# Spreading the expert-weight preparation of the finish phase over the prologue and the first batch

A Trainium2 kernel in raw Bass, reviewed for correctness before it was run.

## The reference

~~~python
import numpy as np
import jax
import jax.numpy as jnp
def _softmax(x, axis=-1):
    return jax.nn.softmax(x, axis=axis)
def _gelu(x):
    return jax.nn.gelu(x, approximate=True)
def _silu(x):
    return jax.nn.silu(x)
def _sigmoid(x):
    return jax.nn.sigmoid(x)
def _layernorm(x, axis=-1, eps=1e-05):
    m = jnp.mean(x, axis=axis, keepdims=True)
    v = jnp.var(x, axis=axis, keepdims=True)
    return (x - m) / jnp.sqrt(v + eps)
def _scatter_add(tgt, idx, src, axis=0):
    return tgt.at[idx].add(src)
def _segment_sum(src, seg, n):
    return jax.ops.segment_sum(src, seg, n)
kernel_name = 'mk_seq_preln_d1_jaxref_r4_22fa54'
def setup_inputs(seed: int=0):
    np.random.seed(seed)
    _w = jnp.asarray
    def _L0_attn_setup():
        import math
        import jax, jax.numpy as jnp
        import numpy as np
        B, S, D_MODEL, H = (2, 512, 256, 16)
        HEAD_DIM = D_MODEL // H
        NUM_BUCKETS = 32
        MAX_DISTANCE = 128
        SCALING = HEAD_DIM ** (-0.5)
        def _relative_position_bucket(relative_position, num_buckets=NUM_BUCKETS, max_distance=MAX_DISTANCE):
            num_buckets = num_buckets // 2
            relative_buckets = (relative_position > 0).astype(jnp.int32) * num_buckets
            relative_position = jnp.abs(relative_position)
            max_exact = num_buckets // 2
            is_small = relative_position < max_exact
            rp_f = jnp.maximum(relative_position, 1).astype(jnp.float32)
            rel_if_large = max_exact + (jnp.log(rp_f / max_exact) / math.log(max_distance / max_exact) * (num_buckets - max_exact)).astype(jnp.int32)
            rel_if_large = jnp.minimum(rel_if_large, num_buckets - 1)
            relative_buckets = relative_buckets + jnp.where(is_small, relative_position, rel_if_large)
            return relative_buckets
        def compute_bias(rel_emb, q_len, k_len):
            context_position = jnp.arange(q_len)[:, None]
            memory_position = jnp.arange(k_len)[None, :]
            relative_position = memory_position - context_position
            buckets = _relative_position_bucket(relative_position)
            values = rel_emb[buckets]
            return jnp.transpose(values, (2, 0, 1))[None]
        key = jax.random.key(seed)
        ks = jax.random.split(key, 6)
        inp = {'hidden_states': jax.random.normal(ks[0], (B, S, D_MODEL), jnp.float32), 'Wq': jax.random.normal(ks[1], (D_MODEL, D_MODEL), jnp.float32) * D_MODEL ** (-0.5), 'Wk': jax.random.normal(ks[2], (D_MODEL, D_MODEL), jnp.float32) * D_MODEL ** (-0.5), 'Wv': jax.random.normal(ks[3], (D_MODEL, D_MODEL), jnp.float32) * D_MODEL ** (-0.5), 'Wo': jax.random.normal(ks[4], (D_MODEL, D_MODEL), jnp.float32) * D_MODEL ** (-0.5), 'rel_emb': jax.random.normal(ks[5], (NUM_BUCKETS, H), jnp.float32)}
        return inp
    _L0_attn_in = _L0_attn_setup()
    def _L0_ffn_setup():
        import jax, jax.numpy as jnp
        import numpy as np
        DIM = 256
        HID = 256
        N_ROUTED = 7
        N_SHARED = 1
        TOP_K = 2
        B, S = (4, 512)
        key = jax.random.key(seed)
        ks = jax.random.split(key, 8)
        sc = 0.02
        return {'x': jax.random.normal(ks[0], (B, S, DIM), jnp.float32), 'gate_w': jax.random.normal(ks[1], (N_ROUTED, DIM), jnp.float32) * sc, 'expert_bias': jnp.zeros((N_ROUTED,), jnp.float32), 'sw1': jax.random.normal(ks[2], (DIM, HID), jnp.float32) * sc, 'sb1': jnp.zeros((HID,), jnp.float32), 'sw2': jax.random.normal(ks[3], (HID, DIM), jnp.float32) * sc, 'sb2': jnp.zeros((DIM,), jnp.float32), 'rw1': jax.random.normal(ks[4], (N_ROUTED, DIM, HID), jnp.float32) * sc, 'rb1': jnp.zeros((N_ROUTED, HID), jnp.float32), 'rw2': jax.random.normal(ks[5], (N_ROUTED, HID, DIM), jnp.float32) * sc, 'rb2': jnp.zeros((N_ROUTED, DIM), jnp.float32)}
    _L0_ffn_in = _L0_ffn_setup()
    _d = {'L0_attn_hidden_states': _L0_attn_in['hidden_states'], 'L0_attn_Wq': _L0_attn_in['Wq'], 'L0_attn_Wk': _L0_attn_in['Wk'], 'L0_attn_Wv': _L0_attn_in['Wv'], 'L0_attn_Wo': _L0_attn_in['Wo'], 'L0_attn_rel_emb': _L0_attn_in['rel_emb'], 'L0_ffn_gate_w': _L0_ffn_in['gate_w'], 'L0_ffn_expert_bias': _L0_ffn_in['expert_bias'], 'L0_ffn_sw1': _L0_ffn_in['sw1'], 'L0_ffn_sb1': _L0_ffn_in['sb1'], 'L0_ffn_sw2': _L0_ffn_in['sw2'], 'L0_ffn_sb2': _L0_ffn_in['sb2'], 'L0_ffn_rw1': _L0_ffn_in['rw1'], 'L0_ffn_rb1': _L0_ffn_in['rb1'], 'L0_ffn_rw2': _L0_ffn_in['rw2'], 'L0_ffn_rb2': _L0_ffn_in['rb2']}
    _x0 = _d['L0_attn_hidden_states']
    _d['L0_attn_hidden_states'] = jax.random.normal(jax.random.fold_in(jax.random.key(seed), 1), (8, 512, 256), dtype=_x0.dtype)
    del _x0
    return _d
def reference(L0_attn_hidden_states, L0_attn_Wq, L0_attn_Wk, L0_attn_Wv, L0_attn_Wo, L0_attn_rel_emb, L0_ffn_gate_w, L0_ffn_expert_bias, L0_ffn_sw1, L0_ffn_sb1, L0_ffn_sw2, L0_ffn_sb2, L0_ffn_rw1, L0_ffn_rb1, L0_ffn_rw2, L0_ffn_rb2):
    def _L0_attn_ref(hidden_states, Wq, Wk, Wv, Wo, rel_emb):
        import math
        import jax, jax.numpy as jnp
        import numpy as np
        B, S, D_MODEL, H = (2, 512, 256, 16)
        HEAD_DIM = D_MODEL // H
        NUM_BUCKETS = 32
        MAX_DISTANCE = 128
        SCALING = HEAD_DIM ** (-0.5)
        def _relative_position_bucket(relative_position, num_buckets=NUM_BUCKETS, max_distance=MAX_DISTANCE):
            num_buckets = num_buckets // 2
            relative_buckets = (relative_position > 0).astype(jnp.int32) * num_buckets
            relative_position = jnp.abs(relative_position)
            max_exact = num_buckets // 2
            is_small = relative_position < max_exact
            rp_f = jnp.maximum(relative_position, 1).astype(jnp.float32)
            rel_if_large = max_exact + (jnp.log(rp_f / max_exact) / math.log(max_distance / max_exact) * (num_buckets - max_exact)).astype(jnp.int32)
            rel_if_large = jnp.minimum(rel_if_large, num_buckets - 1)
            relative_buckets = relative_buckets + jnp.where(is_small, relative_position, rel_if_large)
            return relative_buckets
        def compute_bias(rel_emb, q_len, k_len):
            context_position = jnp.arange(q_len)[:, None]
            memory_position = jnp.arange(k_len)[None, :]
            relative_position = memory_position - context_position
            buckets = _relative_position_bucket(relative_position)
            values = rel_emb[buckets]
            return jnp.transpose(values, (2, 0, 1))[None]
        b, s, _ = hidden_states.shape
        def shape(x):
            return x.reshape(b, s, H, HEAD_DIM).transpose(0, 2, 1, 3)
        q = shape(hidden_states @ Wq.T)
        k = shape(hidden_states @ Wk.T)
        v = shape(hidden_states @ Wv.T)
        position_bias = compute_bias(rel_emb, s, s)
        scores = jnp.einsum('bhqd,bhkd->bhqk', q, k) * SCALING + position_bias
        attn = jax.nn.softmax(scores, axis=-1)
        ctx = jnp.einsum('bhqk,bhkd->bhqd', attn, v)
        ctx = ctx.transpose(0, 2, 1, 3).reshape(b, s, D_MODEL)
        return ctx @ Wo.T
    def _L0_ffn_ref(x, gate_w, expert_bias, sw1, sb1, sw2, sb2, rw1, rb1, rw2, rb2):
        import jax, jax.numpy as jnp
        import numpy as np
        DIM = 256
        HID = 256
        N_ROUTED = 7
        N_SHARED = 1
        TOP_K = 2
        B, S = (4, 512)
        b, s, d = x.shape
        xf = x.reshape(-1, d)
        sh = jax.nn.gelu(xf @ sw1 + sb1, approximate=False) @ sw2 + sb2
        sh = sh / N_SHARED
        logits = xf @ gate_w.T + jax.lax.stop_gradient(expert_bias)
        topv, topi = jax.lax.top_k(logits, TOP_K)
        w = jax.nn.softmax(topv, axis=-1)
        combine = jnp.sum(jax.nn.one_hot(topi, N_ROUTED, dtype=xf.dtype) * w[..., None], axis=1)
        h = jax.nn.gelu(jnp.einsum('td,edh->eth', xf, rw1) + rb1[:, None, :], approximate=False)
        out_e = jnp.einsum('eth,ehd->etd', h, rw2) + rb2[:, None, :]
        routed = jnp.einsum('te,etd->td', combine, out_e)
        return (sh + routed).reshape(b, s, d)
    x = L0_attn_hidden_states
    x = x + _L0_attn_ref(_layernorm(x, axis=-1), L0_attn_Wq, L0_attn_Wk, L0_attn_Wv, L0_attn_Wo, L0_attn_rel_emb)
    x = x + _L0_ffn_ref(_layernorm(x, axis=-1), L0_ffn_gate_w, L0_ffn_expert_bias, L0_ffn_sw1, L0_ffn_sb1, L0_ffn_sw2, L0_ffn_sb2, L0_ffn_rw1, L0_ffn_rb1, L0_ffn_rw2, L0_ffn_rb2)
    return x
_drawn_inputs = setup_inputs
def setup_inputs(seed=0):
    import zlib
    import numpy as np
    out = dict(_drawn_inputs(seed))
    spreads = {'L0_ffn_expert_bias': (0.0, 0.1),
     'L0_ffn_sb1': (0.0, 0.511),
     'L0_ffn_sb2': (0.0, 0.1),
     'L0_ffn_rb1': (0.0, 0.641),
     'L0_ffn_rb2': (0.0, 0.1)}
    factors = {}
    for name, (base, spread) in spreads.items():
        noise = np.random.default_rng([zlib.crc32(name.encode()), seed]).standard_normal(out[name].shape)
        drawn = base * np.exp(spread * noise) if base else spread * noise
        out[name] = jnp.asarray(drawn.astype(out[name].dtype))
    for name, factor in factors.items():
        out[name] = (out[name] * factor).astype(out[name].dtype)
    return out
~~~

## The kernel before

This version passed the check below.

Parts that the change does not touch are left out, as marked.

~~~python
from contextlib import ExitStack
import concourse.bass as bass
from concourse import mybir
F32 = mybir.dt.float32
F32R = mybir.dt.float32r
BF16 = mybir.dt.bfloat16
U32 = mybir.dt.uint32
ALU = mybir.AluOpType
ACT = mybir.ActivationFunctionType
P = 128
B, S, D = 8, 512, 256
H, DH = 16, 16
TT = S // P
MC = D // P
HG, HPG = 4, 4
NI = HG * B
QUADS = NI // 4
SCALE = DH ** -0.5
NB = 32
FAR = 91
NE = 8
NR = 7
HID = 256
EPS = 1e-5
BIG = 3.0e38
VLEN = 1024
TW = 896
BW = 2 * (FAR - 1) + P
KQ = 64
KM = 3
KF = 8
KS = KQ + KM + KF
RING = 4
WS = 4
BY_VECTOR = (2, 5, 6, 9, 13, 14)
ORDER = (slice(None, None, -1), slice(None))
HL = ((0, 0), (0, 1), (1, 0))
# ... lines 38 to 41 left out
DW = B // 2 * H * S // P
# ... lines 43 to 50 left out
def layer_kernel(nc, x, wqT, wkT, wvT, woT, rel_emb, gateT, expert_bias, w1, b1, w2, b2,
# ... lines 52 to 54 left out
    def dram(name, shape, dt):
        return nc.dram_tensor(name, shape, dt).ap()
# ... lines 57 to 65 left out
    with top:
        def mk(ctx):
            return (lambda n, s, d: ctx.enter_context(nc.sbuf_tensor(n, s, d)),
                    lambda n, s, d: ctx.enter_context(nc.psum_tensor(n, s, d)),
                    lambda n: ctx.enter_context(nc.semaphore(n)))
# ... lines 71 to 155 left out
def project(nc, mk, g):
# ... lines 157 to 159 left out
    with ExitStack() as ctx:
# ... lines 161 to 176 left out
        NEAR_FIRST = 2
        w_loaded, w_hi, w_lo = sem("w_loaded"), sem("w_hi"), sem("w_lo")
        x_loaded = [sem("x_loaded0"), sem("x_loaded1")]
        half_set = sem("half_set")
# ... lines 181 to 194 left out
        with nc.Block() as block:
            @block.sync
            def _(sp):
# ... lines 198 to 230 left out
                with sp.Fori(1, B // 2 - 1) as i:
                    for par in range(2):
                        slot(2 * i + par, par, i, True)
                slot(B - 2, 0, 3, False)
                for m in range(4):
                    wait_apart(sp, passed, qk_out[m], 16 * (B - 2))
                wait_apart(sp, passed, v_out, 16 * (B - 2))
                loads["step"](sp, 0, 0)
                slot(B - 1, 1, 3, False)
                for j in range(NEAR_FIRST, HPG):
                    loads["near"](sp, 0, j)
# ... lines 242 to 258 left out
            def _(dve):
                def weights_lo():
                    for n in range(3):
                        dve.wait_ge(w_hi, n + 1)
                        dve.tensor_tensor(w_p[:, 1, n], w_f[:, n], w_p[:, 0, n], ALU.subtract).then_inc(w_lo, 1)
                def bias():
                    dve.wait_ge(bias_hi, 1)
# ... lines 266 to 295 left out
                def slot(b, par, i, one, two):
                    for m in range(4):
                        if m == 2 and one:
                            normalise(b + 1, 1 - par, False)
                        dve.wait_ge(qk_hi, 4 * b + m + 1)
                        dve.scalar_tensor_tensor(out=qk[:, m, 1], in0=pQ[:, m % 2, ORDER[m // 2]], scalar=SCALE if m < 2 else 1.0,
# ... lines 302 to 307 left out
                normalise(0, 0, True)
                weights_lo()
                normalised_lo(0, 0)
                bias()
# ... lines 312 to 314 left out
                with dve.Fori(1, B // 2 - 1) as i:
                    for par in range(2):
                        slot(2 * i + par, par, i, True, True)
                slot(B - 2, 0, 3, True, False)
                slot(B - 1, 1, 3, False, False)
            @block.scalar
            def _(act):
                def normalised_hi(b, par):
                    for c in range(MC):
                        act.wait_ge(xT_mm, 2 * b + c + 1)
                        act.activation(xT[:, par, 0, c], pT[:, c], ACT.Copy).then_inc(hiT, 1)
                def slot(b, par, one, first=False):
                    for m in range(4):
                        act.wait_ge(qk_mm, 4 * b + m + 1)
# ... lines 329 to 357 left out
                slot(B - 2, 0, True)
                slot(B - 1, 1, False)
            @block.tensor
            def _(pe):
                def turn(b, par, first=False):
                    pe.wait_ge(xh_done, 4 * b + 4)
                    if not first:
                        pe.wait_ge(loT, 2 * b)
                    for c in range(MC):
                        for t in range(TT):
                            ins = pe.transpose(pT[:, c, P * t:P * t + P], xh[:, t, P * c:P * c + P], ident[:])
                        ins.then_inc(xT_mm, 1)
                def slot(b, par, one, first=False):
                    pe.wait_ge(loT, 2 * b + 2)
                    for m in range(4):
# ... lines 373 to 399 left out
                turn(0, 0, True)
                pe.wait_ge(w_lo, 3)
                slot(0, 0, True, True)
                slot(1, 1, True)
# ... lines 404 to 406 left out
                slot(B - 2, 0, True)
                slot(B - 1, 1, False)
def load_weights(sp, g, k):
    w = (g["w1"], g["w2"])[k % 2][k // 2]
# ... lines 411 to 418 left out
def attend(nc, mk, g):
# ... lines 420 to 425 left out
    with ExitStack() as ctx:
# ... lines 427 to 445 left out
        PLACES = [*range(TURN1 + 1), "pair 1", *range(TURN1 + 1, TURN0 + 1), "pair 0", *range(TURN0 + 1, 16)]
        BANK = {what: k % 3 for k, what in enumerate(PLACES)}
        HELD = {what: PLACES[k - 3] for k, what in enumerate(PLACES)}
# ... lines 449 to 454 left out
        with nc.Block() as block:
            @block.sync
            def _(sp):
# ... lines 458 to 465 left out
                def store_ctx(quad, r, par):
                    sp.dma_start(ctx_dram[4 * (quad % 2) + r, quad // 2], ctx_sb[:, par]).then_inc(c_out[par], 16)
                def slot(s, u, quad, first=False, load=True):
                    if not (first and u < 2):
                        wait_apart(sp, passed, evac, s - 1)
# ... lines 471 to 499 left out
                for u in range(4):
                    slot(NI - 4 + u, u, QUADS - 1, load=False)
                    if u == 1:
                        for par in range(2):
# ... lines 504 to 514 left out
            def _(pool):
# ... lines 516 to 518 left out
                wait_apart(pool, passed, ones_set, 2)
                def split(m, pair):
                    wait_apart(pool, passed, max_done, MAX0 + 16 * m + 8 * pair + 8)
                    wait_apart(pool, passed, turned, TURNED0 + 2 * m + pair - 1)
# ... lines 523 to 531 left out
                with pool.Fori(0, QUADS) as i:
                    for u in range(4):
                        m = 4 * i + u
                        split(m, 0)
                        split(m, 1)
                        wait_apart(pool, passed, v_ld[u], 16 * (i + 1))
                        wait_apart(pool, passed, pv_done, PV0 + 4 * m - 4)
# ... lines 539 to 541 left out
            def _(dve):
# ... lines 543 to 556 left out
                def add_band(n, u, quad, r):
# ... lines 558 to 563 left out
                    dve.tensor_tensor(pE[:, t, a:z], pE[:, t, a:z], bandV[:, j, lead:lead + z - a],
                                      ALU.add).then_inc(biased, 1)
                def slot(n, u, quad, last=False):
                    for r in range(16):
                        ahead, unit = divmod(16 + r + LEAD, 16)
# ... lines 569 to 585 left out
            def _(act):
                def copy_max(m, pair, first=False):
                    act.wait_ge(turned, TURNED0 + 2 * m + pair + 1)
                    if not first:
                        act.wait_ge(m_ld[pair], 32 * m)
                    act.activation(mrow[:, pair], pS[0:2 * KM, BANK[f"pair {pair}"]], ACT.Copy).then_inc(m_copied, 1)
                def send_max(m, pair, r):
                    act.wait_ge(m_copied, 2 * m + pair + 1)
                    for jj in range(2):
                        act.dma_start(raw(q_st[KQ:KQ + KM, r, 2 * pair + jj]), raw(mrow[KM * jj:KM * jj + KM, pair])
                                      ).then_inc(m_ld[pair], 16)
                def slot(n, u, quad, first=False, last=False):
                    for r in range(16):
                        if r == 0 and not (first and u < 2):
# ... lines 600 to 634 left out
            def _(pe):
# ... lines 636 to 662 left out
                def exponents(n, r, j, t, quad, u, first):
# ... lines 664 to 672 left out
                    if 4 * j + t not in BY_VECTOR:
                        a, z = band(t)
                        lead = a - band_start(t)
                        for part in range(2):
                            ins = pe.matmul(pE[:, t, a:z], ident_r[:], bandT[:, j, part, lead:lead + z - a],
                                            start=False, stop=part == 1, skip_group_check=True)
                    ins.then_inc(e_mm, 1)
                def values(n, par, t, first=False):
                    if t == 0:
                        pe.wait_ge(exp_done, 16 * n + 16)
# ... lines 683 to 688 left out
                    ins.then_inc(pv_done, 1)
                def slot(n, u, quad, first=False, last=False):
                    for r in range(16):
                        j, t = r // 4, r % 4
# ... lines 693 to 711 left out
                for u in range(4):
                    slot(NI - 4 + u, u, QUADS - 1, last=True)
                for t in range(TT):
                    values(NI - 1, 1, t)
def finish(nc, mk, g):
    passed, ident = g["passed"], g["ident"]
    ctx_dram, rden_dram = g["ctx_dram"], g["rden_dram"]
    wst, x1, wo_f, ga_f, eb, b1s, b2s = (g[n] for n in ("wst", "x1", "wo_f", "ga_f", "eb", "b1s", "b2s"))
    cn, rb = g["cn"], g["rb"]
    wst_ld, x_ld, small_ld = g["wst_ld"], g["x_ld"], g["small_ld"]
    with ExitStack() as ctx:
        sb, ps, sem = mk(ctx)
        wo_p = sb("wo_p", [P, 2, MC, D], F32R)
        ga_p = sb("ga_p", [P, 2, MC, NR], F32R)
        w1p = sb("w1p", [P, NE, 2, MC, HID], F32R)
        w2p = sb("w2p", [P, NE, 2, MC, D], F32R)
        den = sb("den_late", [P, DW], F32)
        cT = sb("cT", [P, 2, MC, S], F32R)
        stats = sb("stats2", [P, TT, 6], F32)
        mv = sb("mv2", [P, TT, 2], F32)
        half = sb("half2", [P, TT], F32)
        rtmp = sb("rtmp2", [P, 2, TT], F32)
        rstd = sb("rstd2", [P, TT], F32)
        xh = sb("xh2", [P, TT, D], F32)
        x2T = sb("x2T", [P, 2, MC, 2, S], F32R)
        lgT = sb("lgT", [NE, S], F32)
        logits = sb("logits", [P, TT, NE], F32)
        top = sb("top8", [P, TT, 8], F32)
        where = sb("where8", [P, TT, 8], U32)
        at = sb("at", [P, TT, 2], F32)
        number = sb("number", [P, NE], F32)
        gap, ex, w_sum, w_one, w_two = (sb(k, [P, TT], F32) for k in ("gap", "ex", "w_sum", "w_one", "w_two"))
        first_pick = sb("first_pick", [P, TT, NE], F32)
        second_pick = sb("second_pick", [P, TT, NE], F32)
        combine = sb("combine", [P, 2, TT, NE], F32)
        cTs = sb("cTs", [NE, S], F32)
        h_f = sb("h_f", [P, 2, 2, S], F32)
        h_p = sb("h_p", [P, 2, 2, 2, S], F32R)
        pU = ps("pU", [P, 2, 2, S], F32)
        pD = ps("pD", [P, 2, 2, D], F32)
        pX = ps("pX", [P, 2, S], F32)
        names = ("den_ld den_inv w_hi w_lo small_hi small_lo half_set2 lg_set numbered c_ready c_hi "
                 "c_lo wo_mm x1_add st2 var2 chain2 rstd2d xh2d xT2_mm xT2_hi xT2_lo g_mm g_copied gT_mm lg_done "
                 "gap_done ex_done chosen u_mm h_done h_hi h_lo d_mm acc c_turn cT_done").split()
        s = {n: sem(n) for n in names}
        st = [sem("out_st0"), sem("out_st1")]
        CH = 18
        def pairs(eng, batch):
            for par in range(2):
                batch(par, par, 0, par == 0, False)
            with eng.Fori(1, B // 2 - 1) as i:
                for par in range(2):
                    batch(2 * i + par, par, i, False, False)
            for par in range(2):
                batch(B - 2 + par, par, B // 2 - 1, False, par == 1)
        with nc.Block() as block:
            @block.sync
            def _(sp):
                for par in range(2):
                    wait_apart(sp, passed, g["c_out"][par], 16 * NI // 2)
                sp.dma_start(den[:], den_rows(ctx_dram, 2 * DH * S, DW, 1, DH * S)).then_inc(s["den_ld"], 16)
                for k in range(4, 2 * NE):
                    if k >= WS:
                        wait_apart(sp, passed, s["w_lo"], k - WS + 1)
                    load_weights(sp, g, k)
                wait_apart(sp, passed, s["c_lo"], 2)
                load_context(sp, g, 1)
                wait_apart(sp, passed, s["den_inv"], 1)
                sp.dma_start(den_rows(rden_dram, S, DW, 1), den[:]).then_inc(g["rden_out"][1], 16)
                wait_apart(sp, passed, g["rden_out"][1], 16)
                def batch(b, par, i, first, last):
                    if not (isinstance(b, int) and b >= B - 2):
                        wait_apart(sp, passed, s["c_lo"], 2 * b + 4)
                        load_context(sp, g, b + 2)
                    wait_apart(sp, passed, s["acc"], 32 * b + 32)
                    sp.dma_start(g["out_t"][b], x1[:, par]).then_inc(st[par], 16)
                    if not (isinstance(b, int) and b >= B - 2):
                        wait_apart(sp, passed, st[par], 16 * (i + 1))
                        sp.dma_start(x1[:, par], g["x_t"][b + 2]).then_inc(x_ld[par], 16)
                pairs(sp, batch)
                for par in range(2):
                    wait_apart(sp, passed, st[par], 8 * B)
            @block.gpsimd
            def _(pool):
                pool.memset(half[:], -0.5).then_inc(s["half_set2"], 1)
                pool.memset(lgT[:], -BIG).then_inc(s["lg_set"], 1)
                for e in range(NE):
                    pool.memset(number[:, e:e + 1], float(e)).then_inc(s["numbered"], 1)
                wait_apart(pool, passed, s["half_set2"], 1)
                def inverse_deviation(b):
                    wait_apart(pool, passed, s["var2"], 4 * b + 4)
                    _, ins = rsqrt_steps(pool, passed, mv, half[:], rstd[:], rtmp, s["chain2"], 5 * b)
                    ins.then_inc(s["rstd2d"], 1)
                inverse_deviation(0)
                with pool.Fori(1, B) as b:
                    inverse_deviation(b)
            @block.vector
            def _(dve):
                def weights_lo(k):
                    dve.wait_ge(s["w_hi"], k + 1)
                    dve.tensor_tensor((w1p, w2p)[k % 2][:, k // 2, 1], wst[:, k % WS], (w1p, w2p)[k % 2][:, k // 2, 0],
                                      ALU.subtract).then_inc(s["w_lo"], 1)
                def context(b):
                    dve.wait_ge(g["cn_ld"], 16 * 2 * MC * (b + 1))
                    dve.tensor_tensor(cn[:], cn[:], rb[:], ALU.mult).then_inc(s["c_ready"], 1)
                def context_lo(b):
                    for c in range(MC):
                        dve.wait_ge(s["c_hi"], 2 * b + c + 1)
                        dve.tensor_tensor(cT[:, 1, c], cn[:, c], cT[:, 0, c], ALU.subtract).then_inc(s["c_lo"], 1)
                def residual(b, par, i):
                    dve.wait_ge(x_ld[par], 16 * (i + 1))
                    for t2 in range(2):
                        dve.wait_ge(s["wo_mm"], 2 * b + t2 + 1)
                        dve.tensor_tensor(x1[:, par, 2 * t2:2 * t2 + 2], pX[:, t2].rearrange("p (u d) -> p u d", u=2),
                                          x1[:, par, 2 * t2:2 * t2 + 2], ALU.add).then_inc(s["x1_add"], 1)
                    wait_apart(dve, passed, s["x1_add"], 2 * b + 2)
                    for t in range(TT):
                        dve.bn_stats(stats[:, t], x1[:, par, t]).then_inc(s["st2"], 1)
                    for t in range(TT):
                        wait_apart(dve, passed, s["st2"], 4 * b + t + 1)
                        dve.bn_aggr(mv[:, t], stats[:, t]).then_inc(s["var2"], 1)
                def normalise(b, par):
                    dve.wait_ge(s["rstd2d"], b + 1)
                    for t in range(TT):
                        dve.tensor_scalar(xh[:, t], x1[:, par, t], mv[:, t, 0:1], rstd[:, t:t + 1],
                                          ALU.subtract, ALU.mult).then_inc(s["xh2d"], 1)
                def lows(b, par):
                    for c in range(MC):
                        dve.wait_ge(s["xT2_hi"], 2 * b + c + 1)
                        dve.tensor_tensor(x2T[:, par, c, 1], pX[:, c], x2T[:, par, c, 0], ALU.subtract).then_inc(s["xT2_lo"], 1)
                def gate(b):
                    dve.wait_ge(s["g_mm"], b + 1)
                    dve.tensor_scalar(lgT[0:NR], pX[0:NR, 0], eb[:, 0:1], None, ALU.add).then_inc(s["g_copied"], 1)
                def choose(b, par):
                    count = CH * b
                    def link(ins):
                        nonlocal count
                        ins.then_inc(s["chosen"], 1)
                        count = count + 1
                        wait_apart(dve, passed, s["chosen"], count)
                    def spread(t):
                        return t.unsqueeze(2).to_broadcast([P, TT, NE])
                    numbers = number[:].unsqueeze(1).to_broadcast([P, TT, NE])
                    dve.wait_ge(s["gT_mm"], b + 1)
                    dve.tensor_copy(logits[:], pX[:, 1, 0:TT * NE].rearrange("p (t e) -> p t e", t=TT)).then_inc(s["lg_done"], 1)
                    wait_apart(dve, passed, s["lg_done"], b + 1)
                    for t in range(TT):
                        dve.max(top[:, t], logits[:, t]).then_inc(s["chosen"], 1)
                    count = count + TT
                    wait_apart(dve, passed, s["chosen"], count)
                    dve.tensor_tensor(gap[:], top[:, :, 1], top[:, :, 0], ALU.subtract).then_inc(s["gap_done"], 1)
                    for t in range(TT):
                        dve.max_index(where[:, t], top[:, t], logits[:, t]).then_inc(s["chosen"], 1)
                    count = count + TT
                    wait_apart(dve, passed, s["chosen"], count)
                    link(dve.tensor_copy(at[:], where[:, :, 0:2]))
                    link(dve.tensor_tensor(first_pick[:], numbers, spread(at[:, :, 0]), ALU.is_equal))
                    link(dve.tensor_tensor(second_pick[:], numbers, spread(at[:, :, 1]), ALU.is_equal))
                    dve.wait_ge(s["ex_done"], b + 1)
                    link(dve.tensor_scalar(w_sum[:], ex[:], 1.0, None, ALU.add))
                    link(dve.reciprocal(w_one[:], w_sum[:]))
                    link(dve.tensor_tensor(w_two[:], ex[:], w_one[:], ALU.mult))
                    link(dve.tensor_tensor(first_pick[:], first_pick[:], spread(w_one[:]), ALU.mult))
                    link(dve.tensor_tensor(second_pick[:], second_pick[:], spread(w_two[:]), ALU.mult))
                    link(dve.tensor_tensor(combine[:, par], first_pick[:], second_pick[:], ALU.add))
                    link(dve.memset(combine[:, par, :, NR:NE], 1.0))
                def mix(b, par, i, stage):
                    if stage == 0:
                        context(b)
                    if stage == 1:
                        context_lo(b)
                    if stage == 3:
                        residual(b, par, i)
                    if stage == 4:
                        normalise(b, par)
                    if stage == 5:
                        lows(b, par)
                    if stage == 6:
                        gate(b)
                    if stage == 7:
                        choose(b, par)
                def low(n, e):
                    for m in range(2):
                        dve.wait_ge(s["h_hi"], 2 * n + m + 1)
                        dve.tensor_tensor(h_p[:, e % 2, 1, m], h_f[:, e % 2, m], h_p[:, e % 2, 0, m],
                                          ALU.subtract).then_inc(s["h_lo"], 1)
                def add(b, par, e, first):
                    n = NE * b + e
                    for t in range(TT):
                        if t % 2 == 0:
                            dve.wait_ge(s["d_mm"], 2 * n + t // 2 + 1)
                        row = x1[:, par, t]
                        if not (first and e == 0):
                            dve.wait_ge(s["acc"], 4 * n + t - 3)
                        dve.scalar_tensor_tensor(out=row, in0=pD[:, t // 2, t % 2], scalar=combine[:, par, t, e:e + 1],
                                                 in1=row, op0=ALU.mult, op1=ALU.add).then_inc(s["acc"], 1)
                def batch(b, par, i, first, last):
                    for e in range(NE):
                        if not (last and e == NE - 1):
                            low(NE * b + e + 1, (e + 1) % NE)
                        add(b, par, e, first)
                        if not last:
                            mix(b + 1, 1 - par, i + par, e)
                dve.wait_ge(s["lg_set"], 1)
                dve.wait_ge(s["numbered"], NE)
                for stage in range(NE):
                    mix(0, 0, 0, stage)
                    if stage == 0:
                        dve.wait_ge(s["small_hi"], 1)
                        dve.tensor_tensor(wo_p[:, 1], wo_f[:], wo_p[:, 0], ALU.subtract).then_inc(s["small_lo"], 1)
                    if stage == 1:
                        dve.wait_ge(s["small_hi"], 2)
                        dve.tensor_tensor(ga_p[:, 1], ga_f[:], ga_p[:, 0], ALU.subtract).then_inc(s["small_lo"], 1)
                        dve.wait_ge(s["den_ld"], 16)
                        dve.reciprocal(den[:], den[:]).then_inc(s["den_inv"], 1)
                    for k in range(2 * stage, 2 * stage + 2):
                        weights_lo(k)
                low(0, 0)
                pairs(dve, batch)
            @block.scalar
            def _(act):
                def weights_hi(k):
                    act.wait_ge(wst_ld[k % WS], 16 * (k // WS + 1))
                    act.activation((w1p, w2p)[k % 2][:, k // 2, 0], wst[:, k % WS], ACT.Copy).then_inc(s["w_hi"], 1)
                def mix(b, par, stage):
                    if stage == 0:
                        act.wait_ge(s["c_ready"], b + 1)
                        if not (isinstance(b, int) and b == 0):
                            act.wait_ge(s["wo_mm"], 2 * b)
                        for c in range(MC):
                            act.activation(cT[:, 0, c], cn[:, c], ACT.Copy).then_inc(s["c_hi"], 1)
                    if stage == 5:
                        for c in range(MC):
                            act.wait_ge(s["xT2_mm"], 2 * b + c + 1)
                            act.activation(x2T[:, par, c, 0], pX[:, c], ACT.Copy).then_inc(s["xT2_hi"], 1)
                    if stage == 7:
                        act.wait_ge(s["gap_done"], b + 1)
                        act.activation(ex[:], gap[:], ACT.Exp).then_inc(s["ex_done"], 1)
                def hidden(n, e, first):
                    for m in range(2):
                        act.wait_ge(s["u_mm"], 2 * n + m + 1)
                        if not first:
                            act.wait_ge(s["h_lo"], 2 * n + m - 3)
                        act.activation(h_f[:, e % 2, m], pU[:, e % 2, m], ACT.Gelu, bias=b1s[:, e, m:m + 1]).then_inc(s["h_done"], 1)
                        if not first:
                            act.wait_ge(s["d_mm"], 2 * n - 2)
                        act.activation(h_p[:, e % 2, 0, m], pU[:, e % 2, m], ACT.Gelu, bias=b1s[:, e, m:m + 1]).then_inc(s["h_hi"], 1)
                def batch(b, par, i, first, last):
                    for e in range(NE):
                        if not (last and e == NE - 1):
                            hidden(NE * b + e + 1, (e + 1) % NE, first and e == 0)
                        if e == 1:
                            act.wait_ge(s["c_turn"], b + 1)
                            act.activation(cTs[:], pX[0:NE, 1], ACT.Copy).then_inc(s["cT_done"], 1)
                        if not last:
                            mix(b + 1, 1 - par, e)
                act.wait_ge(small_ld, 80)
                act.activation(wo_p[:, 0], wo_f[:], ACT.Copy).then_inc(s["small_hi"], 1)
                act.activation(ga_p[:, 0], ga_f[:], ACT.Copy).then_inc(s["small_hi"], 1)
                for stage in range(NE):
                    mix(0, 0, stage)
                    for k in range(2 * stage, 2 * stage + 2):
                        weights_hi(k)
                hidden(0, 0, True)
                pairs(act, batch)
            @block.tensor
            def _(pe):
                def mix(b, par, stage):
                    again = not (isinstance(b, int) and b == 0)
                    if stage == 2:
                        pe.wait_ge(s["c_lo"], 2 * b + 2)
                        if again:
                            pe.wait_ge(s["cT_done"], b)
                        for t2 in range(2):
                            for u in range(2):
                                t = 2 * t2 + u
                                for k, (c, (a, z)) in enumerate((c, hl) for c in range(MC) for hl in HL):
                                    ins = pe.matmul(pX[:, t2, D * u:D * u + D], cT[:, a, c, P * t:P * t + P], wo_p[:, z, c],
                                                    start=k == 0, stop=k == 5)
                            ins.then_inc(s["wo_mm"], 1)
                    if stage == 5:
                        pe.wait_ge(s["xh2d"], 4 * b + 4)
                        for c in range(MC):
                            for t in range(TT):
                                ins = pe.transpose(pX[:, c, P * t:P * t + P], xh[:, t, P * c:P * c + P], ident[:])
                            ins.then_inc(s["xT2_mm"], 1)
                    if stage == 6:
                        pe.wait_ge(s["xT2_lo"], 2 * b + 2)
                        for k, (c, (a, z)) in enumerate((c, hl) for c in range(MC) for hl in HL):
                            ins = pe.matmul(pX[0:NR, 0], ga_p[:, a, c], x2T[:, par, c, z], start=k == 0, stop=k == 5)
                        ins.then_inc(s["g_mm"], 1)
                    if stage == 7:
                        wait_apart(pe, passed, s["g_copied"], b + 1)
                        for t in range(TT):
                            ins = pe.transpose(pX[:, 1, NE * t:NE * t + NE], lgT[:, P * t:P * t + P], ident[0:NE, 0:NE])
                        ins.then_inc(s["gT_mm"], 1)
                def up(b, par, e, first=False):
                    n = NE * b + e
                    for m in range(2):
                        if not first:
                            pe.wait_ge(s["h_hi"], 2 * n + m - 3)
                        for k, (c, (a, z)) in enumerate((c, hl) for c in range(MC) for hl in HL):
                            ins = pe.matmul(pU[:, e % 2, m], w1p[:, e, a, c, P * m:P * m + P], x2T[:, par, c, z],
                                            start=k == 0, stop=k == 5)
                        ins.then_inc(s["u_mm"], 1)
                def down(b, e, first):
                    n = NE * b + e
                    pe.wait_ge(s["h_lo"], 2 * n + 2)
                    for t2 in range(2):
                        if not first:
                            pe.wait_ge(s["acc"], 4 * n + 2 * t2 - 2)
                        for u in range(2):
                            t = 2 * t2 + u
                            if e == NE - 1:
                                pe.matmul(pD[:, t2, u], cTs[:, P * t:P * t + P], b2s[:], start=True, stop=False)
                            for k, (m, (a, z)) in enumerate((m, hl) for m in range(2) for hl in HL):
                                ins = pe.matmul(pD[:, t2, u], h_p[:, e % 2, a, m, P * t:P * t + P], w2p[:, e, z, m],
                                                start=k == 0 and e < NE - 1, stop=k == 5)
                        ins.then_inc(s["d_mm"], 1)
                def batch(b, par, i, first, last):
                    for e in range(NE):
                        if e < NE - 1:
                            up(b, par, e + 1, first and e == 0)
                        elif not last:
                            up(b + 1, 1 - par, 0)
                        if e == 0:
                            pe.wait_ge(s["chosen"], CH * b + CH)
                            for t in range(TT):
                                ins = pe.transpose(pX[0:NE, 1, P * t:P * t + P], combine[:, par, t], ident[:])
                            ins.then_inc(s["c_turn"], 1)
                        if not last:
                            mix(b + 1, 1 - par, e)
                        if e == NE - 1:
                            pe.wait_ge(s["cT_done"], b + 1)
                        down(b, e, first and e == 0)
                pe.wait_ge(s["small_lo"], 2)
                for stage in range(NE):
                    mix(0, 0, stage)
                pe.wait_ge(s["w_lo"], 2 * NE)
                up(0, 0, 0, True)
                pairs(pe, batch)
def bucket_tables():
    import math
    import numpy as np
    def bucket(d):
        n = np.abs(d)
        f = np.maximum(n, 1).astype(np.float32)
        far = 8 + (np.log(f / np.float32(8)) / np.float32(math.log(16)) * np.float32(8)).astype(np.int32)
        return (d > 0) * 16 + np.where(n < 8, n, np.minimum(far, 15))
    def hot(b, used):
        t = np.zeros((NB, b.size), np.float32)
        t[b.ravel()[used.ravel()], np.arange(b.size)[used.ravel()]] = 1
        return t
    y = np.arange(VLEN)
    used = y < 2 * S - 1
    d = y - (S - 1)
    near = hot(bucket(np.where(used, d, 0)), used)
    far_b, far_u = np.zeros((TT, S), np.int64), np.zeros((TT, S), bool)
    q = np.arange(S)
    for kt in range(TT):
        a, z = band(kt)
        far_b[kt] = np.where(q < a, bucket(np.array(-S)), bucket(np.array(S)))
        far_u[kt] = (q < a) | (q >= z)
    rows = np.zeros((KM + KF, S), np.float32)
    rows[:KM] = 1
    for k in range(KF):
        rows[KM + k, P * (k % TT):P * (k % TT) + P] = 1
    return near, hot(far_b, far_u), rows
def kernel(**inputs):
    import numpy as np
    import concourse.bacc as bacc
    from concourse.bass_utils import run_bass_kernel_spmd
    def a(name):
        return np.asarray(inputs["L0_" + name])
    near, far, rows = bucket_tables()
    args = {
        "x": a("attn_hidden_states"),
        "wqT": a("attn_Wq").T, "wkT": a("attn_Wk").T, "wvT": a("attn_Wv").T, "woT": a("attn_Wo").T,
        "rel_emb": a("attn_rel_emb"), "gateT": a("ffn_gate_w").T, "expert_bias": a("ffn_expert_bias"),
        "w1": np.concatenate([a("ffn_rw1"), a("ffn_sw1")[None]]),
        "b1": np.concatenate([a("ffn_rb1"), a("ffn_sb1")[None]]).reshape(NE, 2, P).transpose(2, 0, 1),
        "w2": np.concatenate([a("ffn_rw2"), a("ffn_sw2")[None]]),
        "b2": np.concatenate([a("ffn_rb2"), a("ffn_sb2")[None]]),
        "by_distance": near, "far_table": far, "key_rows": rows,
    }
    nc = bacc.Bacc("TRN2", target_bir_lowering=False, num_devices=1)
    arrays, aps = {}, {}
    for name, v in args.items():
        v = np.ascontiguousarray(v)
        arrays["in_" + name] = v
        aps[name] = nc.dram_tensor("in_" + name, v.shape, mybir.dt.from_np(v.dtype), kind="ExternalInput").ap()
    out = nc.dram_tensor("out_0", (B, S, D), F32, kind="ExternalOutput").ap()
    layer_kernel(nc, out=out, **aps)
    r = run_bass_kernel_spmd(nc, [arrays], core_ids=[0])
    return r.results[0]["out_0"]
~~~

## The change

The finish phase splits each expert weight matrix into a high and a low F32R part, and it used to do so for all sixteen matrices before the first expert matmul. This version prepares the first eight matrices in the prologue, one per stage, and the other eight in pairs during the first four expert steps of batch 0. The tensor engine now waits for each matrix just before its first use instead of waiting once for all sixteen. The aim is to start the expert matmuls earlier and to overlap the remaining weight loads with them.

~~~diff
--- before.py
+++ after.py
@@ -908,8 +908,11 @@
                 def batch(b, par, i, first, last):
                     for e in range(NE):
                         if not (last and e == NE - 1):
                             low(NE * b + e + 1, (e + 1) % NE)
+                        if first and e < NE // 2:
+                            weights_lo(NE + 2 * e)
+                            weights_lo(NE + 2 * e + 1)
                         add(b, par, e, first)
                         if not last:
                             mix(b + 1, 1 - par, i + par, e)
                 dve.wait_ge(s["lg_set"], 1)
@@ -923,10 +926,9 @@
                         dve.wait_ge(s["small_hi"], 2)
                         dve.tensor_tensor(ga_p[:, 1], ga_f[:], ga_p[:, 0], ALU.subtract).then_inc(s["small_lo"], 1)
                         dve.wait_ge(s["den_ld"], 16)
                         dve.reciprocal(den[:], den[:]).then_inc(s["den_inv"], 1)
-                    for k in range(2 * stage, 2 * stage + 2):
-                        weights_lo(k)
+                    weights_lo(stage)
                 low(0, 0)
                 pairs(dve, batch)
             @block.scalar
             def _(act):
@@ -959,8 +961,11 @@
                 def batch(b, par, i, first, last):
                     for e in range(NE):
                         if not (last and e == NE - 1):
                             hidden(NE * b + e + 1, (e + 1) % NE, first and e == 0)
+                        if first and e < NE // 2:
+                            weights_hi(NE + 2 * e)
+                            weights_hi(NE + 2 * e + 1)
                         if e == 1:
                             act.wait_ge(s["c_turn"], b + 1)
                             act.activation(cTs[:], pX[0:NE, 1], ACT.Copy).then_inc(s["cT_done"], 1)
                         if not last:
@@ -969,10 +974,9 @@
                 act.activation(wo_p[:, 0], wo_f[:], ACT.Copy).then_inc(s["small_hi"], 1)
                 act.activation(ga_p[:, 0], ga_f[:], ACT.Copy).then_inc(s["small_hi"], 1)
                 for stage in range(NE):
                     mix(0, 0, stage)
-                    for k in range(2 * stage, 2 * stage + 2):
-                        weights_hi(k)
+                    weights_hi(stage)
                 hidden(0, 0, True)
                 pairs(act, batch)
             @block.tensor
             def _(pe):
@@ -1004,20 +1008,24 @@
                         wait_apart(pe, passed, s["g_copied"], b + 1)
                         for t in range(TT):
                             ins = pe.transpose(pX[:, 1, NE * t:NE * t + NE], lgT[:, P * t:P * t + P], ident[0:NE, 0:NE])
                         ins.then_inc(s["gT_mm"], 1)
-                def up(b, par, e, first=False):
+                def up(b, par, e, first=False, split=False):
                     n = NE * b + e
+                    if split:
+                        pe.wait_ge(s["w_lo"], 2 * e + 1)
                     for m in range(2):
                         if not first:
                             pe.wait_ge(s["h_hi"], 2 * n + m - 3)
                         for k, (c, (a, z)) in enumerate((c, hl) for c in range(MC) for hl in HL):
                             ins = pe.matmul(pU[:, e % 2, m], w1p[:, e, a, c, P * m:P * m + P], x2T[:, par, c, z],
                                             start=k == 0, stop=k == 5)
                         ins.then_inc(s["u_mm"], 1)
-                def down(b, e, first):
+                def down(b, e, first, split):
                     n = NE * b + e
                     pe.wait_ge(s["h_lo"], 2 * n + 2)
+                    if split:
+                        pe.wait_ge(s["w_lo"], 2 * e + 2)
                     for t2 in range(2):
                         if not first:
                             pe.wait_ge(s["acc"], 4 * n + 2 * t2 - 2)
                         for u in range(2):
@@ -1030,9 +1038,9 @@
                         ins.then_inc(s["d_mm"], 1)
                 def batch(b, par, i, first, last):
                     for e in range(NE):
                         if e < NE - 1:
-                            up(b, par, e + 1, first and e == 0)
+                            up(b, par, e + 1, first and e == 0, first)
                         elif not last:
                             up(b + 1, 1 - par, 0)
                         if e == 0:
                             pe.wait_ge(s["chosen"], CH * b + CH)
@@ -1042,14 +1050,13 @@
                         if not last:
                             mix(b + 1, 1 - par, e)
                         if e == NE - 1:
                             pe.wait_ge(s["cT_done"], b + 1)
-                        down(b, e, first and e == 0)
+                        down(b, e, first and e == 0, first)
                 pe.wait_ge(s["small_lo"], 2)
                 for stage in range(NE):
                     mix(0, 0, stage)
-                pe.wait_ge(s["w_lo"], 2 * NE)
-                up(0, 0, 0, True)
+                up(0, 0, 0, True, True)
                 pairs(pe, batch)
 def bucket_tables():
     import math
     import numpy as np
~~~

## The check

The check is the build for the chip, then a run in the instruction-level simulator with its race detector on. The run must end, and the outputs must be finite and agree with the reference within bounds. The ways it can end:

A. it passes
B. a data race: two accesses to the same memory (SBUF, PSUM or DRAM) that nothing orders, a PSUM bank conflict among them
C. a semaphore race: a wait that different increments can meet, or an increment or clear that is not ordered with a wait and can change what the wait sees
D. deadlock or hang: instructions wait on each other for ever, whether the build finds the cycle, the simulator stops, or the run times out
E. NaN or inf turns up in an output or on the way
F. wrong values: finite, but they differ from the reference by more than the check allows
G. a read of memory that was never written or still holds another tile's data, or an access out of bounds
H. the build refuses the kernel: no space, an operand or instruction that the hardware rules do not allow, or a check of the builder such as low-precision accumulation
I. the chip stops the program with an error

## The review, before the run

**Weight counts.** The prologue runs `weights_hi(stage)` and `weights_lo(stage)` for k = 0..7. Batch 0 adds `NE + 2 * e` and `NE + 2 * e + 1` for e = 0..3, so k = 8..15. Each k is done once, in order, on both engines. `first` is true only for b = 0 in `pairs`, so no `Fori` trip repeats the work. `w_lo` is 8 after the prologue, 10 after e = 0, and 12 only after e = 1.

**Weights against matmuls.** `up` reads `w1p[:, e]`, which is k = 2e, and waits for `2 * e + 1`. `down` reads `w2p[:, e]`, which is k = 2e+1, and waits for `2 * e + 2`. Both waits are exact. Later batches need none, because PE has already seen 16 by `down(0, 7)`.

**Staging slots.** A load of k into `wst[:, k % WS]` waits for `w_lo` >= k - 3, so the earlier holder has been read by both engines. `weights_hi` waits for `16 * (k // WS + 1)`, which matches. This is safe against overwrite.

**Prologue.** Loads k = 4..11 need `w_lo` of at most 8, which the prologue reaches. `den_ld` is issued ahead of the load loop, and `small_lo` still arrives at stages 0 and 1. No cycle here.

**PSUM and numerics.** The banks of `pU`, `pD` and `pX` keep their previous waits. The arithmetic, shapes and dtypes are unchanged. The added work touches only `wst`, `w1p` and `w2p`.

**The sync queue.** This deserves the least trust, because the change leaves its order as it was. In program order it runs `for k in range(4, 2 * NE)` with `wait_apart(sp, passed, s["w_lo"], k - WS + 1)`. Only after that loop does it reach `wait_apart(sp, passed, s["c_lo"], 2)` and `load_context(sp, g, 1)`. The load of k = 14 needs `w_lo` = 11 and that of k = 15 needs 12. The context load for batch 1 therefore sits behind `w_lo` = 12.

Vector's side of batch 0, e = 0:
- `low(1, 1)` can run: PE's `up(0, 0, 1)` needs `w_lo` >= 3, and ACT's `hidden` follows it.
- `weights_lo(8)` and `weights_lo(9)` can run: their loads needed `w_lo` of 5 and 6. `w_lo` becomes 10.
- `add(0, 0, 0)` can run: `down(0, 0)` needs `h_lo` 2 and `w_lo` 2.
- `mix(1, 1, 0, 0)` calls `context(1)`, which waits on `cn_ld` for `16 * 2 * MC * (b + 1)` = 128. Batch 0's context supplies 64, and the rest comes from `load_context(sp, g, 1)`.

Sync can issue k = 12 and k = 13 with `w_lo` at 9 and 10, then stops at k = 14 waiting for 11. The eleventh increment is `weights_lo(10)`, which vector issues at e = 1, after `context(1)`. Vector waits for sync's context load while sync waits for vector's next weight subtraction.

No other engine can break this. ACT stops in its own stage 0 on `c_ready` >= 2. PE runs on to e = 2 and stops in `mix` stage 2 on `c_lo` >= 4. Pool waits for `var2` of batch 1. Nothing else increments `w_lo`.

The body of `load_context` is not shown. However, `cn` is a single buffer, and batch 1's load is guarded by `c_lo` >= 2, so it cannot have been issued earlier without overwriting batch 0's context. The Trainium skill's "Trainium Architecture — The Big Picture" gives each engine its own instruction stream and program counter, so a later instruction in the sync stream cannot overtake the blocked wait.

The old version escaped because all sixteen `weights_lo` calls preceded batch 0. Sync then always cleared its loop before vector asked for the second context. Issuing the batch 1 context load before the loads of k = 14 and 15 would remove this cycle.

A 1%, B 1%, C 1%, D 95%, E 0.5%, F 0.5%, G 0.5%, H 0.3%, I 0.2%.

Forecast: D

## The result

The version deadlocked.

~~~text
DeadlockException: Deadlock detected!
simulate(): machine quiescent with 10 timeline(s) still parked — deadlock:
  core 0 I-5693: parked on SemWait { wait: SyncWait { sync_type: semaphore, id: 188, ant_name: Some("w_lo"), wait_mode: sem_ge_imm, wait_value: Some(11), wait_reg: None }, receive_overhead_ns: 0 }
  core 0 I-5870: parked on SemWait { wait: SyncWait { sync_type: semaphore, id: 200, ant_name: Some("var2"), wait_mode: sem_ge_reg, wait_value: None, wait_reg: Some("Pool_tmp_5867") }, receive_overhead_ns: 8 }
  core 0 I-6016: parked on SemWait { wait: SyncWait { sync_type: semaphore, id: 101, ant_name: Some("cn_ld"), wait_mode: sem_ge_imm, wait_value: Some(128), wait_reg: None }, receive_overhead_ns: 7 }
  core 0 I-6018: parked on DeviceAcquire { device: Engine { engine: DVE, component: WAIT_STAGE }, role: OTHER, parts: DeviceParts { mask: 65535, mode: 0 } }
  core 0 I-6020: parked on DeviceAcquire { device: Engine { engine: DVE, component: WAIT_STAGE }, role: OTHER, parts: DeviceParts { mask: 65535, mode: 0 } }
  core 0 I-6022: parked on DeviceAcquire { device: Engine { engine: DVE, component: WAIT_STAGE }, role: OTHER, parts: DeviceParts { mask: 65535, mode: 0 } }
  core 0 I-6024: parked on DeviceAcquire { device: Engine { engine: DVE, component: WAIT_STAGE }, role: OTHER, parts: DeviceParts { mask: 65535, mode: 0 } }
  core 0 I-6026: parked on DeviceAcquire { device: Engine { engine: DVE, component: WAIT_STAGE }, role: OTHER, parts: DeviceParts { mask: 65535, mode: 0 } }
  core 0 I-7497: parked on SemWait { wait: SyncWait { sync_type: semaphore, id: 194, ant_name: Some("c_ready"), wait_mode: sem_ge_imm, wait_value: Some(2), wait_reg: None }, receive_overhead_ns: 4 }
  core 0 I-8418: parked on SemWait { wait: SyncWait { sync_type: semaphore, id: 196, ant_name: Some("c_lo"), wait_mode: sem_ge_imm, wait_value: Some(4), wait_reg: None }, receive_overhead_ns: 12 }
  Core 0: DVE waits for SP, SP waits for DVE.
  The program has branches, so an instruction said to be still to come may never run.
  Core 0: DVE is stuck at I-6016 (TensorTensor, kernel.py:816): cn_ld (Sem101) is 64 and must be >= 128. SP I-5697 (DMACopy, kernel.py:416) would add 16, but comes 2 instructions after I-5693, where SP is stuck; 19 more instructions would add to it.
  Core 0: SP is stuck at I-5693 (DMACopy, kernel.py:411): w_lo (Sem188) is 10 and must be >= 11. DVE I-6022 (TensorTensor, kernel.py:812) would add 1, but comes 3 instructions after I-6016, where DVE is stuck; 5 more instructions would add to it.
[cut]
~~~

## The repair

A later version passed the same check. Against the failing version:

~~~diff
--- before.py
+++ after.py
@@ -764,26 +764,29 @@
                     batch(2 * i + par, par, i, False, False)
             for par in range(2):
                 batch(B - 2 + par, par, B // 2 - 1, False, par == 1)
         with nc.Block() as block:
             @block.sync
             def _(sp):
                 for par in range(2):
                     wait_apart(sp, passed, g["c_out"][par], 16 * NI // 2)
                 sp.dma_start(den[:], den_rows(ctx_dram, 2 * DH * S, DW, 1, DH * S)).then_inc(s["den_ld"], 16)
-                for k in range(4, 2 * NE):
-                    if k >= WS:
-                        wait_apart(sp, passed, s["w_lo"], k - WS + 1)
+                def weights(k):
+                    wait_apart(sp, passed, s["w_lo"], k - WS + 1)
                     load_weights(sp, g, k)
+                for k in range(WS, 2 * WS):
+                    weights(k)
                 wait_apart(sp, passed, s["c_lo"], 2)
                 load_context(sp, g, 1)
                 wait_apart(sp, passed, s["den_inv"], 1)
                 sp.dma_start(den_rows(rden_dram, S, DW, 1), den[:]).then_inc(g["rden_out"][1], 16)
+                for k in range(2 * WS, 2 * NE):
+                    weights(k)
                 wait_apart(sp, passed, g["rden_out"][1], 16)
                 def batch(b, par, i, first, last):
                     if not (isinstance(b, int) and b >= B - 2):
                         wait_apart(sp, passed, s["c_lo"], 2 * b + 4)
                         load_context(sp, g, b + 2)
                     wait_apart(sp, passed, s["acc"], 32 * b + 32)
                     sp.dma_start(g["out_t"][b], x1[:, par]).then_inc(st[par], 16)
                     if not (isinstance(b, int) and b >= B - 2):
                         wait_apart(sp, passed, st[par], 16 * (i + 1))
~~~

## Which parts matter

Each of these was run through the same check:

- only the part of the repair at lines 773 to 777 (from `for k in range(4, 2 * NE):`) of the failing version: deadlocked, as before

## Why

**Order on the sync engine.** In code order, sync first runs the loop `for k in range(4, 2 * NE):` with `wait_apart(sp, passed, s["w_lo"], k - WS + 1)`. After the loop come `wait_apart(sp, passed, s["c_lo"], 2)` and `load_context(sp, g, 1)`. The wait for 11 belongs to k = 14, since 14 - 4 + 1 = 11, so the load of batch 1's context sits behind it. The change did not touch this order.

**Order on the vector engine.** The prologue now runs `weights_lo(stage)` for k = 0..7. In batch 0 at e = 0 come, in order, `low(1, 1)`, `weights_lo(8)`, `weights_lo(9)`, the adds, and `mix(1, 1, 0, 0)`, which calls `context(1)`. Only then, at e = 1, come the two subtractions of `low(2, 2)` and `weights_lo(10)`, which makes the eleventh increment of `w_lo`.

**The cycle.** Vector in `context(1)` waits for `cn_ld` >= 16 * 2 * 2 * 2 = 128, which needs sync's later context load. Sync waits for `w_lo` >= 11, which needs vector's later `weights_lo(10)`.

The message agrees in every count:
- `w_lo` is 10 and `cn_ld` is 64.
- I-6022 comes three instructions after I-6016: two for `low(2, 2)`, then `weights_lo(10)`. The five more that would add to `w_lo` are k = 11..15.
- I-5697 comes two instructions after I-5693, which fits the load of k = 15 and then the first context copy.
- Besides I-5697, nineteen instructions would add to `cn_ld`. That makes 20: four copies each for `load_context(sp, g, 1)`, two peeled batches and two batches in the loop body. So batch 1's context load had not begun.

The other engines are followers. Scalar waits for `c_ready` >= 2 in stage 0 of batch 1. Tensor waits for `c_lo` >= 4 in stage 2. Gpsimd waits on `var2`. The remaining parked vector instructions queue behind I-6016.

Before the change all sixteen `weights_lo` calls preceded batch 0. Sync could therefore always leave its loop before vector needed batch 1's context.

**The repair.** It is a cure, because it removes one edge of the cycle. Sync loads only k = 4..7 first, which need `w_lo` of at most 4, a value the prologue reaches. It then issues `load_context(sp, g, 1)`, and only later runs `for k in range(2 * WS, 2 * NE):`. Vector gets 128 without a further weight subtraction, reaches e = 1, and raises `w_lo` to 11 and 12 for the last two loads.

The new loop and the shortened one belong together. The run with only lines 773 to 777 replaced deadlocked. By the code, that part drops the loads of k = 8..15 altogether, so `weights_hi(8)` would wait for `wst_ld[0]` >= 48 with only 32 supplied by k = 0 and k = 4. That run's message is not printed, so this is a reading. It shows that shortening the first loop is not enough, and says nothing against the explanation.

Moving all of k = 8..15 is more than the cycle asks. The loads of k = 12 and 13 need 9 and 10, which vector supplies before `context(1)`, so moving k = 14 and 15 alone should do (not run). The den store also ends up ahead of the late loads. `den_inv` is raised in prologue stage 1, so that position has no part in the cycle. The `if k >= WS` test was always true in this loop, since it starts at 4, and its removal has no effect.

The new `w_lo` waits in `up` and `down` have nothing to do with the fault, and the repair leaves them alone.

## On a chip

It would hang on a chip too: sync and vector each wait in their own in-order stream for an increment that lies later in the other's stream. The Trainium skill's "Debugging Trainium Hangs" lists an unsatisfiable set of semaphore waits among the causes of a kernel hang, and the cycle itself follows from the code; no run on a chip is shown.

## The review in hindsight

The review forecast D and named the cycle the tool reports. The deciding step was to lay the unchanged sync program beside the new vector order: "The eleventh increment is `weights_lo(10)`, which vector issues at e = 1, after `context(1)`." It also computed both thresholds, 11 for the load of k = 14 and 128 for `cn_ld`. The message shows both of them, with the current values 10 and 64 that the review's counts give.

It did not rely on the hidden body of `load_context`. It argued from the single `cn` buffer and the `c_lo` >= 2 guard that batch 1's context could not have been loaded earlier, and the tool's count of increments still to come bears that out. It also placed scalar, tensor and gpsimd at the waits where they were found parked, which closed the possibility that another engine could break the cycle.

Its suggested remedy, the context load ahead of k = 14 and 15, is a smaller form of the repair that passed. That smaller form was not run.

## What to carry to other kernels

When work that releases a buffer slot is moved later on one engine, walk the unchanged program of the engine that refills the slot and list, for each wait that a moved release must meet, everything queued behind that wait. If that release now sits after a wait that needs something in its list, the two engines form a cycle, even when every semaphore total still balances. When a repair splits a loop in two, judge both halves together: here the shortened loop without the later one still deadlocked.
